# A change to a kernel

A Trainium2 kernel in Tile for eight cores. Each change is traced through the code before it is run; then its result is given, and at the end why.

## The inputs

From the reference program:

~~~python
kernel_name = 'mk_xattn_ffn_d1_seqx_r4_4e5ba6'
~~~

The reference program's inputs, by name, type and shape, before any split over the cores:

~~~text
x: bfloat16 [8, 112, 256]
ctx_768: bfloat16 [8, 375, 192]
L0_xattn_Wq: bfloat16 [256, 256]
L0_xattn_bq: bfloat16 [256]
L0_xattn_Wk: bfloat16 [192, 256]
L0_xattn_bk: bfloat16 [256]
L0_xattn_Wv: bfloat16 [192, 256]
L0_xattn_bv: bfloat16 [256]
L0_xattn_Wo: bfloat16 [256, 256]
L0_xattn_bo: bfloat16 [256]
L0_ffn_W_exp: bfloat16 [256, 1024]
L0_ffn_b_exp: bfloat16 [1024]
L0_ffn_up_weights: bfloat16 [10, 512, 2, 2]
L0_ffn_up_bias: bfloat16 [1024]
L0_ffn_down_weights: bfloat16 [10, 512, 2, 2]
L0_ffn_W_con: bfloat16 [1024, 256]
L0_ffn_b_con: bfloat16 [256]
L0_ffn_down_bias: bfloat16 [256]
~~~

## The kernel

This version passes the check below.

~~~python
import numpy as np
import ml_dtypes
import concourse.bass as bass
from concourse import masks, mybir
BF = mybir.dt.bfloat16
F32 = mybir.dt.float32
ALU = mybir.AluOpType
ACTF = mybir.ActivationFunctionType
T, D, S, CK, H, DH = 112, 256, 375, 192, 16, 16
KP, NCH = 125, 3
I32 = mybir.dt.int32
ET = mybir.EngineType
LENG = [ET.PE, ET.Activation, ET.DVE]
ENGS = {ET.PE, ET.Activation, ET.DVE, ET.Pool, ET.SP}
ALLC = ("core_a", "core_b", "hbm")
def input_shard_spec():
    return {
        "x": (ALLC, None, None),
        "ctx_768": (ALLC, None, None),
        "L0_ffn_W_exp": (None, ALLC),
        "L0_ffn_b_exp": (ALLC,),
        "L0_ffn_up_bias": (ALLC,),
    }
def _block_consts():
    c = np.zeros((128, 7 * 128 + 127), np.float32)
    b, r = np.arange(128)[:, None] // 64, np.arange(128)[:, None] % 64
    i = np.arange(128)[None, :]
    for s in range(7):
        c[:, 128 * s : 128 * s + 128] = ((i >> (s + 1)) == (r >> s)) & (((i >> s) & 1) == b)
        n = 1 << s
        c[:, 896 + n - 1 : 896 + 2 * n - 1] = (r % n) == np.arange(n)[None, :]
    return c.astype(ml_dtypes.bfloat16)
def _sel_consts():
    c = np.zeros((8, 24, 4, 28), np.float32)
    for core in range(8):
        k0, k1, k2 = core & 1, (core >> 1) & 1, core >> 2
        for i0 in range(2):
            c[core, 8 + 2 * k1 + k0, 2 * k2 + i0, i0] = 1
            c[core, 12 + 2 * k2 + k1, 2 * i0 + k0, 14 + i0] = 1
            for i1 in range(2):
                c[core, 4 + 2 * i0 + k0, 2 * k1 + i1, 2 + 2 * i1 + i0] = 1
                c[core, 12 + 4 + 2 * k2 + i0, 2 * i1 + k1, 14 + 2 + 2 * i1 + i0] = 1
                for i2 in range(2):
                    c[core, 2 * i0 + i1, 2 * k0 + i2, 6 + 4 * i2 + 2 * i1 + i0] = 1
                    c[core, 12 + 8 + 2 * i1 + i0, 2 * i2 + k2, 14 + 6 + 4 * i2 + 2 * i1 + i0] = 1
    return c.reshape(8 * 24, 112).astype(ml_dtypes.bfloat16)
SAFE = 72.0
PIECES = ((0, 48), (48, 80), (80, 112))
QUARTER = float(0x3E800000)
def kernel(tc, ins, outs):
    nc = tc.nc
    out = outs[0]
    V, A, G, PE, SP = nc.vector, nc.scalar, nc.gpsimd, nc.tensor, nc.sync
    consts = _block_consts()
    ctab = nc.inline_tensor(np.ascontiguousarray(consts[:, 0:896]), name="ctab")
    dtab = nc.inline_tensor(np.ascontiguousarray(consts[:, 896:]), name="dtab")
    stab = nc.inline_tensor(_sel_consts(), name="stab")
    with (
        tc.sbuf_pool(name="sb", bufs=1) as sb,
        tc.psum_pool(name="ps", bufs=2) as psS,
        tc.psum_pool(name="po", bufs=1) as psO,
        tc.psum_pool(name="pm", bufs=2) as psM,
        tc.psum_pool(name="pf", bufs=1) as psF,
    ):
        def pm(shape, dt=F32):
            return psM.tile(shape, dt, name="pm")
        def pf(shape, dt=F32):
            return psF.tile(shape, dt, name="pf")
        def psc_tile(p=128):
            return psS.tile([p, 2, 512], F32, name="psc")
        def st(shape, dt, name):
            return sb.tile(shape, dt, name=name)
        x_sb = st([T + 1, D], BF, "x_sb")
        ctx_sb = st([KP, NCH, CK], BF, "ctx_sb")
        cst = st([128, 896], BF, "cst")
        dlt = st([128, 127], BF, "dlt")
        sel = st([24, 112], BF, "sel")
        wq = st([128, 2, D], BF, "wq")
        wk = st([96, 2, D], BF, "wk")
        wv = st([96, 2, D], BF, "wv")
        wo4 = st([128, 4, D], BF, "wo4")
        ones = st([KP, 32], BF, "ones")
        bcol = [st([128, 2], BF, f"bcol{i}") for i in range(2)]
        b32 = [st([128, 2], F32, f"b32{i}") for i in range(2)]
        bvb = st([KP, D], BF, "bvb")
        bxb = st([T, 2, D], BF, "bxb")
        bcd = st([T, D], F32, "bcd")
        x1c = st([T, D], F32, "x1c")
        wex = st([128, 2, 128], BF, "wex")
        wexT = st([128, 257], BF, "wexT")
        wco = st([128, 8, D], BF, "wco")
        upb = st([128, 1], BF, "upb")
        upf = st([128, 1], F32, "upf")
        ubc = st([128, 1], F32, "ubc")
        ubj = st([128, 8], F32, "ubj")
        callr = st([128, 8], F32, "callr")
        w789r = st([24, 512], BF, "w789r")
        wrow = st([14, 256], BF, "wrow")
        idt = st([128, 128], BF, "idt")
        hmask = st([128, 4], BF, "hmask")
        vaug = st([KP, NCH, H, 32], BF, "vaug")
        zer = st([128, 512], BF, "zer")
        dummy = st([1, 2], F32, "dummy")
        epst = st([T, 1], F32, "epst")
        hm8 = st([128, 8], BF, "hm8")
        hmf = st([128, 4], F32, "hmf")
        qs0 = st([128, T], BF, "qs0")
        qs1 = st([128, T], BF, "qs1")
        absb = st([128, 2], BF, "absb")
        kmax = [st([128, 1], F32, f"kmax{i}") for i in range(2)]
        qmax = [st([128, 1], BF, f"qmax{i}") for i in range(2)]
        hk = [st([128, 8], BF, f"hk{i}") for i in range(2)]
        bmax = [st([KP, 1], F32, f"bmax{i}") for i in range(2)]
        shf = st([KP, 1], F32, "shf")
        scl = st([1, 2], I32, "scl")
        sreg = [A.alloc_register(f"sreg{i}") for i in range(2)]
        idb = st([T + 1, T], BF, "idb")
        flag = st([1, 1], I32, "flag")
        ident = idt[:]
        ws = (ins["L0_ffn_up_weights"], ins["L0_ffn_down_weights"])
        g_s = st([128, 257], BF, "g_s")
        g_r = st([128, 8, 257], BF, "g_r")
        u_s = st([128, 257], BF, "u_s")
        u_r = st([128, 8, 257], BF, "u_r")
        d_s = st([128, D], BF, "d_s")
        d_r = st([128, 8, D], BF, "d_r")
        y_s = st([T, D], BF, "y_s")
        y_r = st([T, 8, D], BF, "y_r")
        kT = [st([128, KP * NCH], BF, f"kT{i}") for i in range(2)]
        qb = st([128, 2, 4, T], BF, "qb")
        ctxT = st([96, 2, KP * NCH], BF, "ctxT")
        xnT = st([128, 2, T], BF, "xnT")
        lden = [st([128, 2, T], F32, f"lden{i}") for i in range(2)]
        rden = [st([128, 2, T], F32, f"rden{i}") for i in range(2)]
        attnT = st([128, 4, T], BF, "attnT")
        xn2T = st([128, 2, T], BF, "xn2T")
        gT = st([128, 8, T], BF, "gT")
        def col(i):
            return ins[i].rearrange("(k p) -> p k", k=2)
        def lnorm(src, name, after_stats=None):
            sta = st([T, 6], F32, name + "st")
            mv = st([T, 2], F32, name + "mv")
            sd = st([T, 1], F32, name + "sd")
            rs = st([T, 1], F32, name + "rs")
            o = st([T, D], BF, name + "o")
            V.bn_stats(out=sta[:], in_=src)
            V.bn_aggr(out=mv[:], in_=sta[:])
            A.activation(sd[:], mv[:, 1:2], ACTF.Ln, bias=epst[:])
            A.activation(rs[:], sd[:], ACTF.Exp, scale=-0.5)
            if after_stats:
                after_stats()
            V.tensor_scalar(out=o[:], in0=src, scalar1=mv[:, 0:1], scalar2=rs[:], op0=ALU.subtract, op1=ALU.mult)
            return o
        cctx = tc.collective(
            replica_groups=[list(range(8))],
            shared_outs=[g_r[:], u_r[:], d_r[:], y_r[:]],
            sems=3 + len(PIECES),
        )
        with tc.manual_schedule(engines=ENGS), cctx as cc:
            def rowb(n, p):
                return ins[n].rearrange("(o n) -> o n", o=1).to_broadcast([p, D])
            V.memset(zer[:], 0.0)
            V.memset(wo4[:], 0.0)
            A.dma_start(out=x_sb[0:T], in_=ins["x"][0])
            SP.dma_start(out=ctx_sb[:], in_=ins["ctx_768"][0].rearrange("(p c) d -> p c d", c=NCH))
            A.dma_start(out=wk[:], in_=ins["L0_xattn_Wk"].rearrange("(k p) n -> p k n", k=2))
            A.dma_start(out=wq[:], in_=ins["L0_xattn_Wq"].rearrange("(k p) n -> p k n", k=2))
            masks.make_identity(nc, idt[:])
            G.dma_start(out=bcol[1][:], in_=col("L0_xattn_bk"))
            G.dma_start(out=bcol[0][:], in_=col("L0_xattn_bq"))
            G.memset(idb[96 : T + 1], 1.0)
            G.tensor_copy(idb[0:T], ident[0:T, 0:T])
            pid = SP.partition_id()
            for m in range(2):
                SP.dma_start(out=wrow[7 * m : 7 * m + 7, :], in_=ws[m][0:7, bass.ds(pid * 64, 64)].rearrange("s r a b -> s (r a b)"))
            SP.dma_start(out=dlt[:], in_=dtab[:, :])
            SP.dma_start(out=cst[:], in_=ctab[:, :])
            SP.dma_start(out=wv[:], in_=ins["L0_xattn_Wv"].rearrange("(k p) n -> p k n", k=2))
            for m in range(2):
                SP.dma_start(out=w789r[12 * m : 12 * m + 12, :], in_=ws[m][7:10].rearrange("s (q p) a b -> (s q) (p a b)", q=4))
            SP.dma_start(out=sel[:], in_=stab[bass.ds(pid * 24, 24), :])
            SP.dma_start(out=bvb[:], in_=rowb("L0_xattn_bv", KP))
            SP.dma_start(out=wex[:], in_=ins["L0_ffn_W_exp"].rearrange("(k p) n -> p k n", k=2))
            SP.dma_start(out=wexT[:, 256:257], in_=ins["L0_ffn_b_exp"].rearrange("(p o) -> p o", o=1))
            SP.dma_start(out=wco[:], in_=ins["L0_ffn_W_con"].rearrange("(g p) c -> p g c", g=8))
            for j in range(4):
                SP.dma_start(
                    out=wo4[32 * j : 32 * j + 16],
                    in_=ins["L0_xattn_Wo"].rearrange("(g j d) n -> j d g n", g=4, j=4)[j],
                )
            SP.dma_start(out=x_sb[T : T + 1], in_=ins["L0_xattn_bo"].rearrange("(o n) -> o n", o=1))
            SP.dma_start(out=upb[:], in_=ins["L0_ffn_up_bias"].rearrange("(p o) -> p o", o=1))
            for i, n in enumerate(("L0_ffn_b_con", "L0_ffn_down_bias")):
                SP.dma_start(out=bxb[:, i], in_=rowb(n, T))
            V.memset(dummy[:], 1.0)
            V.memset(vaug[:, :, :, 16:32], 0.0)
            V.memset(ones[:], 1.0)
            V.memset(epst[:], 1e-5)
            def fill(n, out):
                for i in range(2 * n):
                    PE.matmul(out[:, 64 * (i % 8) : 64 * (i % 8) + 64], zer[:, 0 : out.shape[0]], zer[:, 0:64], start=True, stop=True)
            A.add_instruction(mybir.InstLoadActFuncSet(name=nc.get_next_instruction_name(), engine=ET.Activation, act_func_set_id=6))
            V.tensor_reduce(out=hmask[:], in_=idt[:].rearrange("p (s h e) -> p h s e", s=2, h=4), axis=mybir.AxisListType.XY, op=ALU.max)
            V.tensor_reduce(out=hm8[:], in_=idt[:].rearrange("p (h e) -> p h e", e=16), axis=mybir.AxisListType.X, op=ALU.max)
            V.tensor_single_scalar(out=hm8[:], in_=hm8[:], scalar=-0.25, op=ALU.mult)
            def ctx_t():
                pcs = [pm([96, NCH, 128], BF), pf([96, NCH, 128], BF)]
                for k in range(2):
                    for c in range(NCH):
                        PE.transpose(pcs[k][:, c, 0:KP], ctx_sb[:, c, 96 * k : 96 * k + 96], ident[:KP, :KP])
                ctv = ctxT[:].rearrange("p k (c n) -> p k c n", c=NCH)
                return ctv, pcs
            def kproj(g, pk, k):
                PE.matmul(pk, wk[:, k, 128 * g : 128 * g + 128], ctxT[:, k], start=(k == 0), stop=(k == 1))
            def kevac(g, pk):
                V.tensor_scalar(out=kT[g][:], in0=pk, scalar1=b32[1][:, g : g + 1], scalar2=None, op0=ALU.add)
            def qproj(g, pq):
                for k in range(2):
                    PE.matmul(pq, wq[:, k, 128 * g : 128 * g + 128], xnT[:, k], start=(k == 0), stop=(k == 1))
            def qmask0():
                for h in (2, 3):
                    A.activation(qb[:, 0, h], qs0[:], ACTF.Identity, scale=hmf[:, h : h + 1])
                G.tensor_tensor(out=qb[:, 0, 1], in0=qs0[:], in1=hmask[:, 1:2].to_broadcast([128, T]), op=ALU.mult)
                V.tensor_scalar(out=qb[:, 0, 0], in0=qs0[:], scalar1=hmf[:, 0:1], scalar2=None, op0=ALU.mult)
            def kbound(i):
                V.tensor_reduce(out=kmax[i][:], in_=kT[i][:], axis=mybir.AxisListType.X, op=ALU.max, apply_absolute_value=True)
            def khead(i):
                V.tensor_scalar(out=hk[i][:], in0=hm8[:], scalar1=kmax[i][:], scalar2=None, op0=ALU.mult)
            def qbound(g, pq):
                V.tensor_reduce(out=qmax[g][:], in_=pq[:], axis=mybir.AxisListType.X, op=ALU.max, apply_absolute_value=True)
            def bound(g, pb):
                PE.matmul(pb, qmax[g][:].to_broadcast([128, KP]), hk[g][:], start=True, stop=False)
                PE.matmul(pb, absb[:, g : g + 1].to_broadcast([128, KP]), hk[g][:], start=False, stop=True)
            def least(i, pb):
                V.tensor_reduce(out=bmax[i][:], in_=pb, axis=mybir.AxisListType.X, op=ALU.min)
            def shift():
                V.tensor_scalar(out=shf[:], in0=bmax[0][:], scalar1=SAFE, scalar2=0.0, op0=ALU.add, op1=ALU.min)
            def scale(i):
                V.tensor_scalar(out=scl[:, i : i + 1], in0=bmax[i][0:1, :], scalar1=-SAFE, scalar2=QUARTER, op0=ALU.is_ge, op1=ALU.mult)
            def vproj(c, pv):
                for k in range(2):
                    PE.matmul(pv, ctxT[:, k, KP * c : KP * c + KP], wv[:, k], start=(k == 0), stop=(k == 1))
            def vevac(c, pv):
                V.tensor_tensor(
                    out=vaug[:, c, :, 0:16],
                    in0=pv.rearrange("p (h d) -> p h d", h=H),
                    in1=bvb[:].rearrange("p (h d) -> p h d", h=H),
                    op=ALU.add,
                )
            pe, ps = {}, {}
            def scores(g, c):
                psc = psc_tile(KP)
                for q in range(2):
                    PE.matmul(
                        psc[:, q, 0:448],
                        kT[g][64 * q : 64 * q + 64, KP * c : KP * c + KP],
                        qb[64 * q : 64 * q + 64, g],
                        start=True,
                        stop=True,
                    )
                ps[g, c] = psc
            def exps(g, c):
                psc = ps[g, c]
                pexp = st([KP, 8, T], BF, f"pexp{g}{c}")
                src, dst = psc[:, :, 0:448], pexp[:].rearrange("p (q h) t -> p q (h t)", q=2)
                if g == 0 and c == 0:
                    A.activation(dst, src, ACTF.Exp, bias=shf[:], scale=0.25)
                else:
                    A.activation(dst, src, ACTF.Exp, scale=sreg[g])
                pe[g, c] = pexp
            def pvmm(g, c, po):
                for w in range(2):
                    for q in range(2):
                        for j in range(4):
                            PE.matmul(
                                po[32 * j : 32 * j + 32, w, q],
                                ones[:] if w else vaug[:, c, 8 * g + 4 * q + j],
                                pe[g, c][:, 4 * q + j],
                                start=(c == 0 and w == 0 and q == 0),
                                stop=(c == 2 and w == 1 and q == 1),
                            )
            def log_den(g):
                A.activation(lden[g][:], po[g][:, 1], ACTF.Ln)
            def inv_den(g):
                A.activation(rden[g][:], lden[g][:], ACTF.Exp, scale=-1.0)
            def norm(g):
                V.tensor_tensor(out=attnT[:, 2 * g : 2 * g + 2], in0=po[g][:, 0], in1=rden[g][:], op=ALU.mult)
            wsel = st([128, 2, 2, 7], BF, "wsel")
            wexp = st([128, 508], BF, "wexp")
            c78 = st([128, 2, 2, 2], F32, "c78")
            call = st([128, 2, 2, 4], F32, "call")
            c7s = st([128, 2, 14], F32, "c7s")
            dc = st([128, 2, 8, 128], BF, "dc")
            ta = st([128, 2, 64], F32, "ta")
            tb = st([128, 2, 64], F32, "tb")
            mfull = st([128, 2, 128], BF, "mfull")
            mdT = st([128, 128], BF, "mdT")
            xs = st([128, 256], BF, "xs")
            def pick():
                pw = pf([128, 2, 14])
                for a in range(2):
                    for b in range(2):
                        PE.matmul(
                            pw[64 * b : 64 * b + 64, a],
                            wrow[:].rearrange("s (r e) -> s r e", e=4)[:, :, 2 * a + b],
                            idt[0:14, 0:14],
                            start=(a == 0),
                            stop=(a == 1),
                        )
                V.tensor_copy(wsel[:].rearrange("p a m s -> p a (m s)"), pw[:])
            def expand(lo, hi):
                for s in range(lo, hi):
                    n = 1 << s
                    G.tensor_tensor(
                        out=wexp[:, 4 * n - 4 : 8 * n - 4].rearrange("p (m a q) -> p m a q", m=2, a=2),
                        in0=wsel[:, :, :, s].rearrange("p a m -> p m a").unsqueeze(3).to_broadcast([128, 2, 2, n]),
                        in1=dlt[:, n - 1 : 2 * n - 1].unsqueeze(1).unsqueeze(1).to_broadcast([128, 2, 2, n]),
                        op=ALU.mult,
                    )
            def compose_mm():
                pfs = pf([128, 508])
                for s in range(7):
                    n = 1 << s
                    seg = slice(4 * n - 4, 8 * n - 4)
                    PE.matmul(pfs[:, seg], cst[:, 128 * s : 128 * s + 128], wexp[:, seg], start=(s == 0), stop=(s == 6))
                return pfs
            def compose(pfs, between):
                V.tensor_copy(ta[:, :, 0:2], pfs[:, 0:4].rearrange("p (m a) -> p m a", m=2))
                cur, nxt = ta, tb
                for s in range(1, 7):
                    if s in between:
                        between[s]()
                    n = 1 << s
                    dst = mfull if s == 6 else nxt
                    V.tensor_tensor(
                        out=dst[:, :, 0 : 2 * n].rearrange("p m (a q) -> p m a q", a=2),
                        in0=cur[:, :, 0:n].unsqueeze(2).to_broadcast([128, 2, 2, n]),
                        in1=pfs[:, 4 * n - 4 : 8 * n - 4].rearrange("p (m a q) -> p m a q", m=2, a=2),
                        op=ALU.mult,
                    )
                    cur, nxt = nxt, cur
            def cross_mm():
                pcs = pf([128, 28])
                for e in range(4):
                    PE.matmul(pcs[:], w789r[:].rearrange("r (p e) -> r p e", e=4)[:, :, e], sel[:, 28 * e : 28 * e + 28], start=(e == 0), stop=(e == 3))
                return pcs
            def cross_evac(pcs):
                V.tensor_copy(c7s[:], pcs[:].rearrange("p (m v) -> p m v", m=2))
            def cross():
                G.tensor_tensor(
                    out=c78[:],
                    in0=c7s[:, :, 2:6].rearrange("p m (a g) -> p m a g", a=2),
                    in1=c7s[:, :, 0:2].unsqueeze(2).to_broadcast([128, 2, 2, 2]),
                    op=ALU.mult,
                )
                G.tensor_tensor(
                    out=call[:],
                    in0=c7s[:, :, 6:14].rearrange("p m (a g) -> p m a g", a=2),
                    in1=c78[:].rearrange("p m a g -> p m (a g)").unsqueeze(2).to_broadcast([128, 2, 2, 4]),
                    op=ALU.mult,
                )
            def diags_v():
                for g in range(8):
                    V.tensor_scalar(out=dc[:, 0, g], in0=ident, scalar1=call[:].rearrange("p m a g -> p m (a g)")[:, 0, g : g + 1], scalar2=None, op0=ALU.mult)
            def diags():
                G.tensor_tensor(
                    out=dc[:, 1],
                    in0=ident.unsqueeze(1).to_broadcast([128, 8, 128]),
                    in1=call[:].rearrange("p m a g -> p m (a g)")[:, 1].unsqueeze(2).to_broadcast([128, 8, 128]),
                    op=ALU.mult,
                )
            def wex_t0():
                pw = pm([128, 2, 128], BF)
                for k in range(2):
                    PE.transpose(pw[:, k], wex[:, k], ident)
                return pw
            def wex_t1(pw):
                V.tensor_copy(wexT[:, 0:256].rearrange("p (k n) -> p k n", k=2), pw[:])
            def gmap():
                pg = pf([128, 257])
                PE.matmul(pg[:], mfull[:, 0], wexT[:], start=True, stop=True)
                V.tensor_copy(g_s[:], pg[:])
            def ei(b):
                return 4 * (b & 1) + 2 * ((b >> 1) & 1) + (b >> 2)
            psc0, psc1 = psc_tile(), psc_tile()
            fill(20, psc0[:, 0])
            ctv, pcs = ctx_t()
            fill(3, psc0[:, 1])
            G.tensor_copy(hmf[:], hmask[:])
            G.tensor_copy(b32[1][:], bcol[1][:])
            G.tensor_copy(b32[0][:], bcol[0][:])
            xn = lnorm(x_sb[0:T], "ln1", lambda: [V.tensor_copy(ctv[:, k], pcs[k][:, :, 0:KP]) for k in range(2)])
            pk = pm([128, KP * NCH])
            px = pm([128, 2, T], BF)
            kproj(0, pk[:], 0)
            kproj(0, pk[:], 1)
            for k in range(2):
                PE.transpose(px[:, k], xn[:, 128 * k : 128 * k + 128], ident[:T, :T])
            V.tensor_copy(xnT[:], px[:])
            A.activation(kT[0][:], pk[:], ACTF.Identity, bias=b32[1][:, 0:1])
            pk1 = psc1[:, 0, 0 : KP * NCH]
            pq = [psc1[:, 1, 0:T], pm([128, T])]
            pick()
            fill(3, psc0[:, 1])
            expand(0, 3)
            qproj(0, pq[0])
            kbound(0)
            V.scalar_tensor_tensor(out=absb[:], in0=b32[0][:], scalar=-1.0, in1=b32[0][:], op0=ALU.mult, op1=ALU.max)
            A.activation(qs0[:], pq[0], ACTF.Identity, bias=b32[0][:, 0:1])
            khead(0)
            qbound(0, qs0)
            qmask0()
            expand(3, 7)
            kproj(1, pk1, 0)
            kproj(1, pk1, 1)
            A.activation(kT[1][:], pk1, ACTF.Identity, bias=b32[1][:, 1:2])
            qproj(1, pq[1][:])
            A.activation(qs1[:], pq[1][:], ACTF.Identity, bias=b32[0][:, 1:2])
            fill(4, psc0[:, 1])
            pb0 = pm([KP, 8])
            bound(0, pb0[:])
            pb = psO.tile([KP, 2, D], F32, name="po")
            least(0, pb0[:])
            shift()
            scale(0)
            scores(0, 0)
            px7 = cross_mm()
            vproj(0, pb[:, 0])
            exps(0, 0)
            A.reg_load(sreg[0], scl[:, 0:1])
            vproj(1, pb[:, 1])
            scores(0, 1)
            exps(0, 1)
            cross_evac(px7)
            kbound(1)
            qbound(1, qs1)
            khead(1)
            vevac(0, pb[:, 0])
            G.tensor_tensor(out=qb[:, 1], in0=qs1[:].unsqueeze(1).to_broadcast([128, 4, T]), in1=hmask[:].unsqueeze(2).to_broadcast([128, 4, T]), op=ALU.mult)
            cross()
            diags()
            pfs = compose_mm()
            pb2 = pm([KP, 8])
            bound(1, pb2[:])
            pw = wex_t0()
            scores(0, 2)
            exps(0, 2)
            pv2 = pm([KP, D])
            vproj(2, pv2[:])
            def unsafe_flag():
                V.tensor_scalar(out=flag[:], in0=bmax[0][0:1, :], scalar1=bmax[1][0:1, :], scalar2=-SAFE, op0=ALU.min, op1=ALU.is_lt)
            compose(pfs, {2: lambda: least(1, pb2[:]), 3: unsafe_flag, 4: lambda: scale(1), 6: lambda: wex_t1(pw)})
            A.reg_load(sreg[1], scl[:, 1:2])
            scores(1, 0)
            exps(1, 0)
            unsafe = nc.values_load(flag[0:1, 0:1], engines=LENG, min_val=0, max_val=1)
            scores(1, 1)
            exps(1, 1)
            vevac(1, pb[:, 1])
            gmap()
            n = cc.remote_dma_broadcast_einops(g_r[:], g_s[:], remote_sem=cc.sems[0], repeat="R p f -> S p R f")
            scores(1, 2)
            exps(1, 2)
            vevac(2, pv2[:])
            diags_v()
            G.tensor_copy(upf[:], upb[:])
            G.tensor_copy(
                callr[:].rearrange("p (z y x) -> p z y x", z=2, y=2),
                call[:].rearrange("p m a g -> p m (a g)")[:, 0].rearrange("p (x y z) -> p z y x", x=2, y=2),
            )
            G.tensor_tensor(out=bcd[:], in0=bxb[:, 0], in1=bxb[:, 1], op=ALU.add)
            po = [psO.tile([128, 2, 2, T], F32, name="po"), psM.tile([128, 2, 2, T], F32, name="pm")]
            pvmm(0, 0, po[0])
            pvmm(0, 1, po[0])
            pmt = pf([128, 128], BF)
            PE.transpose(pmt[:], mfull[:, 1], ident)
            V.tensor_copy(mdT[:], pmt[:])
            pvmm(0, 2, po[0])
            px1 = pm([T, D])[:]
            pX = psc_tile()[:, 0, 0:D]
            def xmm(lo, hi):
                for g in range(lo, hi):
                    PE.matmul(pX, dc[:, 1, g], wco[:, g], start=(g == 0), stop=(g == 7))
            xmm(0, 3)
            PE.matmul(px1, idb[:], x_sb[:], start=True, stop=False)
            pvmm(1, 0, po[1])
            pvmm(1, 1, po[1])
            pvmm(1, 2, po[1])
            log_den(0)
            log_den(1)
            inv_den(1)
            inv_den(0)
            norm(1)
            norm(0)
            pus = pf([128, 256])
            with tc.If(unsafe > 0):
                sc = st([T, S], F32, "sc")
                mx = st([T, 1], F32, "mx")
                pr = st([T, S], BF, "pr")
                prT = st([KP, NCH, T], BF, "prT")
                sm = st([T, 1], F32, "sm")
                for h in range(H):
                    b, q, j = h // 4, h // 4 % 2, h % 4
                    ps1 = psO.tile([T, S], F32, name="po")[:]
                    PE.matmul(ps1, qb[64 * q : 64 * q + 64, h // 8, j], kT[h // 8][64 * q : 64 * q + 64], start=True, stop=True)
                    V.tensor_scalar(out=sc[:], in0=ps1, scalar1=0.25, scalar2=1e4, op0=ALU.mult, op1=ALU.min)
                    V.tensor_single_scalar(out=sc[:], in_=sc[:], scalar=-1e4, op=ALU.max)
                    V.tensor_reduce(out=mx[:], in_=sc[:], axis=mybir.AxisListType.X, op=ALU.max)
                    V.tensor_scalar(out=sc[:], in0=sc[:], scalar1=mx[:], scalar2=None, op0=ALU.subtract)
                    A.activation(sc[:], sc[:], ACTF.Exp)
                    V.tensor_reduce(out=sm[:], in_=sc[:], axis=mybir.AxisListType.X, op=ALU.add)
                    V.reciprocal(sm[:], sm[:])
                    V.tensor_scalar(out=pr[:], in0=sc[:], scalar1=sm[:], scalar2=None, op0=ALU.mult)
                    pt1 = psO.tile([KP, NCH, 128], BF, name="po")
                    for c in range(NCH):
                        PE.transpose(pt1[:, c, 0:T], pr[:, KP * c : KP * c + KP], ident[:T, :T])
                    V.tensor_copy(prT[:], pt1[:, :, 0:T])
                    po1 = psO.tile([128, T], F32, name="po")
                    for c in range(NCH):
                        PE.matmul(po1[32 * j : 32 * j + 32], vaug[:, c, h], prT[:, c], start=(c == 0), stop=(c == 2))
                    V.tensor_copy(attnT[32 * j : 32 * j + 32, b], po1[32 * j : 32 * j + 32])
            cc.wait_inc(cc.sems[0], n, acquire=[g_r[:]])
            def usum(k):
                for r in range(8):
                    PE.matmul(pus[:, 128 * k : 128 * k + 128], g_r[:, r, 128 * k : 128 * k + 128], dc[:, 0, ei(r)], start=(r == 0 and k == 0), stop=(r == 7 and k == 1))
            usum(0)
            V.tensor_tensor_reduce(
                out=ubj[:],
                in0=g_r[:, :, 256],
                in1=callr[:],
                scale=1.0,
                scalar=upf[:],
                op0=ALU.mult,
                op1=ALU.add,
                accum_out=ubc[:],
            )
            usum(1)
            for b in range(4):
                PE.matmul(px1, attnT[:, b], wo4[:, b], start=False, stop=(b == 3))
            V.tensor_copy(u_s[:, 256:257], ubc[:])
            A.copy(u_s[:, 0:256], pus[:])
            n1 = cc.remote_dma_broadcast_einops(u_r[:], u_s[:], remote_sem=cc.sems[1], repeat="R p f -> S p R f")
            xmm(3, 8)
            xn2 = lnorm(px1, "ln2", lambda: V.tensor_copy(xs[:], pX))
            pd = pf([128, 256])
            PE.matmul(pd[:], mdT[:], xs[:], start=True, stop=True)
            A.copy(d_s[:], pd[:])
            n3 = cc.remote_dma_broadcast_einops(d_r[:], d_s[:], remote_sem=cc.sems[2], repeat="R p f -> S p R f")
            A.activation(dummy[:, 1:2], epst[0:1, :], ACTF.Gelu)
            px2 = pm([128, 2, T], BF)
            for k in range(2):
                PE.transpose(px2[:, k], xn2[:, 128 * k : 128 * k + 128], ident[:T, :T])
            V.tensor_copy(xn2T[:], px2[:])
            V.tensor_tensor(out=x1c[:], in0=px1, in1=bcd[:], op=ALU.add)
            cc.wait_inc(cc.sems[1], n1, acquire=[u_r[:]])
            cc.wait_inc(cc.sems[2], n3, acquire=[d_r[:]])
            phs = [psc_tile(), psc_tile()]
            for hh in range(2):
                PE.matmul(phs[hh][:, 0, 0:448], ident, u_r[:, 4 * hh : 4 * hh + 4, 256:257].to_broadcast([128, 4, T]), start=True, stop=False)
            py = psO.tile([T, 512], F32, name="po")
            for hh in range(2):
                for g in range(4):
                    for k in range(2):
                        PE.matmul(phs[hh][:, 0, T * g : T * g + T], u_r[:, 4 * hh + g, 128 * k : 128 * k + 128], xn2T[:, k], start=False, stop=(g == 3 and k == 1))
                A.activation(gT[:, 4 * hh : 4 * hh + 4].rearrange("p g t -> p (g t)"), phs[hh][:, 0, 0:448], ACTF.Gelu)
            py = py[:, 0:D]
            for g in range(8):
                PE.matmul(py, gT[:, g], d_r[:, g], start=(g == 0), stop=(g == 7))
            V.tensor_tensor(out=y_s[:], in0=py, in1=x1c[:], op=ALU.add)
            ns = [cc.remote_dma_broadcast_einops(y_r[a:b], y_s[a:b], remote_sem=cc.sems[3 + i], repeat="R p f -> S p R f") for i, (a, b) in enumerate(PIECES)]
            for i, (a, b) in enumerate(PIECES):
                cc.wait_inc(cc.sems[3 + i], ns[i], acquire=[y_r[a:b]])
                (SP, A, SP)[i].dma_start(out=out[:, a:b].rearrange("r p f -> p r f"), in_=y_r[a:b])
~~~

## The check

Each version is built for the chip and then run in the instruction-level simulator with its race detector on. The run must end, and the outputs must be finite and agree with the reference within bounds. A version can fail by a data race, a semaphore race, a deadlock, NaN or inf, wrong values, a read of memory that it has not written, or a refusal by the build. The simulator fills memory that was never written with NaN and refuses most reads of bytes that still belong to an earlier tile. Tile gives a tile its slot at its first write; tiles of one tag take their slots in the order in which the code first writes them, while other ready work may be reordered; a deadlock over slots is found when the kernel is built.

## Change 1, to the kernel above

~~~diff
--- before.py
+++ after.py
@@ -196,9 +196,9 @@
             V.memset(vaug[:, :, :, 16:32], 0.0)
             V.memset(ones[:], 1.0)
             V.memset(epst[:], 1e-5)
-            def fill(n, out):
-                for i in range(2 * n):
-                    PE.matmul(out[:, 64 * (i % 8) : 64 * (i % 8) + 64], zer[:, 0 : out.shape[0]], zer[:, 0:64], start=True, stop=True)
+            def fill(n, out, w=64):
+                for i in range(n):
+                    PE.matmul(out[:, w * (i % 4) : w * (i % 4) + w], zer[:, 0 : out.shape[0]], zer[:, 0:w], start=True, stop=True)
             A.add_instruction(mybir.InstLoadActFuncSet(name=nc.get_next_instruction_name(), engine=ET.Activation, act_func_set_id=6))
             V.tensor_reduce(out=hmask[:], in_=idt[:].rearrange("p (s h e) -> p h s e", s=2, h=4), axis=mybir.AxisListType.XY, op=ALU.max)
             V.tensor_reduce(out=hm8[:], in_=idt[:].rearrange("p (h e) -> p h e", e=16), axis=mybir.AxisListType.X, op=ALU.max)
@@ -240,11 +240,11 @@
             def vproj(c, pv):
                 for k in range(2):
                     PE.matmul(pv, ctxT[:, k, KP * c : KP * c + KP], wv[:, k], start=(k == 0), stop=(k == 1))
-            def vevac(c, pv):
+            def vevac(c, n, pv):
                 V.tensor_tensor(
-                    out=vaug[:, c, :, 0:16],
-                    in0=pv.rearrange("p (h d) -> p h d", h=H),
-                    in1=bvb[:].rearrange("p (h d) -> p h d", h=H),
+                    out=vaug[:, c : c + n, :, 0:16],
+                    in0=pv.rearrange("p c (h d) -> p c h d", h=H),
+                    in1=bvb[:].rearrange("p (h d) -> p h d", h=H).unsqueeze(1).to_broadcast([KP, n, H, DH]),
                     op=ALU.add,
                 )
             pe, ps = {}, {}
@@ -269,16 +269,23 @@
                     A.activation(dst, src, ACTF.Exp, scale=sreg[g])
                 pe[g, c] = pexp
             def pvmm(g, c, po):
-                for w in range(2):
-                    for q in range(2):
-                        for j in range(4):
-                            PE.matmul(
-                                po[32 * j : 32 * j + 32, w, q],
-                                ones[:] if w else vaug[:, c, 8 * g + 4 * q + j],
-                                pe[g, c][:, 4 * q + j],
-                                start=(c == 0 and w == 0 and q == 0),
-                                stop=(c == 2 and w == 1 and q == 1),
-                            )
+                for q in range(2):
+                    for j in range(4):
+                        PE.matmul(
+                            po[32 * j : 32 * j + 32, 0, q],
+                            vaug[:, c, 8 * g + 4 * q + j],
+                            pe[g, c][:, 4 * q + j],
+                            start=(c == 0 and q == 0),
+                            stop=False,
+                        )
+                for j in range(4):
+                    PE.matmul(
+                        po[32 * j : 32 * j + 32, 1],
+                        ones[:],
+                        pe[g, c][:].rearrange("p (q j) t -> p j q t", q=2)[:, j],
+                        start=False,
+                        stop=(c == 2),
+                    )
             def log_den(g):
                 A.activation(lden[g][:], po[g][:, 1], ACTF.Ln)
             def inv_den(g):
@@ -383,9 +390,10 @@
             def ei(b):
                 return 4 * (b & 1) + 2 * ((b >> 1) & 1) + (b >> 2)
             psc0, psc1 = psc_tile(), psc_tile()
+            fill(10, psc0[:, 0], 128)
             fill(20, psc0[:, 0])
             ctv, pcs = ctx_t()
-            fill(3, psc0[:, 1])
+            fill(6, psc0[:, 1])
             G.tensor_copy(hmf[:], hmask[:])
             G.tensor_copy(b32[1][:], bcol[1][:])
             G.tensor_copy(b32[0][:], bcol[0][:])
@@ -401,7 +409,7 @@
             pk1 = psc1[:, 0, 0 : KP * NCH]
             pq = [psc1[:, 1, 0:T], pm([128, T])]
             pick()
-            fill(3, psc0[:, 1])
+            fill(6, psc0[:, 1])
             expand(0, 3)
             qproj(0, pq[0])
             kbound(0)
@@ -416,7 +424,7 @@
             A.activation(kT[1][:], pk1, ACTF.Identity, bias=b32[1][:, 1:2])
             qproj(1, pq[1][:])
             A.activation(qs1[:], pq[1][:], ACTF.Identity, bias=b32[0][:, 1:2])
-            fill(4, psc0[:, 1])
+            fill(8, psc0[:, 1])
             pb0 = pm([KP, 8])
             bound(0, pb0[:])
             pb = psO.tile([KP, 2, D], F32, name="po")
@@ -435,7 +443,7 @@
             kbound(1)
             qbound(1, qs1)
             khead(1)
-            vevac(0, pb[:, 0])
+            vevac(0, 2, pb[:])
             G.tensor_tensor(out=qb[:, 1], in0=qs1[:].unsqueeze(1).to_broadcast([128, 4, T]), in1=hmask[:].unsqueeze(2).to_broadcast([128, 4, T]), op=ALU.mult)
             cross()
             diags()
@@ -453,15 +461,18 @@
             A.reg_load(sreg[1], scl[:, 1:2])
             scores(1, 0)
             exps(1, 0)
+            po = [psO.tile([128, 2, 2, T], F32, name="po")]
+            pvmm(0, 0, po[0])
+            pvmm(0, 1, po[0])
             unsafe = nc.values_load(flag[0:1, 0:1], engines=LENG, min_val=0, max_val=1)
             scores(1, 1)
             exps(1, 1)
-            vevac(1, pb[:, 1])
+            pvmm(0, 2, po[0])
+            vevac(2, 1, pv2[:].unsqueeze(1))
             gmap()
             n = cc.remote_dma_broadcast_einops(g_r[:], g_s[:], remote_sem=cc.sems[0], repeat="R p f -> S p R f")
             scores(1, 2)
             exps(1, 2)
-            vevac(2, pv2[:])
             diags_v()
             G.tensor_copy(upf[:], upb[:])
             G.tensor_copy(
@@ -469,21 +480,18 @@
                 call[:].rearrange("p m a g -> p m (a g)")[:, 0].rearrange("p (x y z) -> p z y x", x=2, y=2),
             )
             G.tensor_tensor(out=bcd[:], in0=bxb[:, 0], in1=bxb[:, 1], op=ALU.add)
-            po = [psO.tile([128, 2, 2, T], F32, name="po"), psM.tile([128, 2, 2, T], F32, name="pm")]
-            pvmm(0, 0, po[0])
-            pvmm(0, 1, po[0])
             pmt = pf([128, 128], BF)
             PE.transpose(pmt[:], mfull[:, 1], ident)
             V.tensor_copy(mdT[:], pmt[:])
-            pvmm(0, 2, po[0])
             px1 = pm([T, D])[:]
             pX = psc_tile()[:, 0, 0:D]
             def xmm(lo, hi):
                 for g in range(lo, hi):
                     PE.matmul(pX, dc[:, 1, g], wco[:, g], start=(g == 0), stop=(g == 7))
+            po.append(pm([128, 2, 2, T]))
+            pvmm(1, 0, po[1])
             xmm(0, 3)
             PE.matmul(px1, idb[:], x_sb[:], start=True, stop=False)
-            pvmm(1, 0, po[1])
             pvmm(1, 1, po[1])
             pvmm(1, 2, po[1])
             log_den(0)
~~~

### Trace

1. The diff hunk by hunk.
 - `fill` gains `w` and runs `n` matmuls of `w` columns at `w * (i % 4)`. It reads `zer` and writes the psc slots.
 - `vevac(c, n, pv)` adds the bias for `n` chunks at once into `vaug[:, c : c + n, :, 0:16]`.
 - `pvmm` keeps eight V matmuls and folds eight denominator matmuls into four, each covering both q.
 - The fill calls change: a new `fill(10, psc0[:, 0], 128)`, and counts 6, 6 and 8.
 - `vevac(0, 2, pb[:])` replaces `vevac(0, ...)`, and the later `vevac(1, ...)` is gone.
 - `po[0]` (tag po) with `pvmm(0, 0)` and `pvmm(0, 1)` moves up behind `exps(1, 0)`. `pvmm(0, 2)` moves behind `exps(1, 1)`, followed by `vevac(2, 1, pv2[:].unsqueeze(1))`.
 - `po[1]` (tag pm) is now created after `px1`, and `pvmm(1, 0)` precedes `xmm(0, 3)`.
 - No semaphore or collective line changes.

2. Fills. With w=128, i=0 writes columns 0:128, i=3 writes 384:512, and i=9 writes 128:256. All stay inside the 512 fp32 of one bank. `zer` is [128, 512], so `zer[:, 0:128]` is in range for both operands, and `V.memset(zer[:], 0.0)` writes it first. With w=64 the columns reach only 256. psc0 is not read for a result, so fewer columns lose nothing. The range closes on `w * (i % 4) + w` ≤ 512.

3. `vevac` shapes. For `vevac(0, 2, pb[:])`, in0 is [125, 2, 256] seen as [125, 2, 16, 16]. The bias is broadcast to [125, 2, 16, 16], and the output is `vaug[:, 0:2, :, 0:16]` of the same shape. There is one PSUM input and one SBUF input on VectorE, as the Trainium skill's PSUM page allows. Are both halves of pb written by then? `vproj(0, pb[:, 0])` and `vproj(1, pb[:, 1])` both precede the call. The second start clears bits only, not the first half's data, and the first group has ended by then. The two halves closed by that call are chunks 0 and 1; chunk 2 remains for the later call.

4. `pvmm` layout. For j the moving operand is `pexp` viewed as (q j) t, with j taken: [125, 2, 112], q stepping 4*112 elements. The output `po[32j:32j+32, 1]` is [32, 2, 112], 224 columns. The stationary operand is `ones` [125, 32]. The tile is 4*112*4 = 1792 bytes, one bank. Is an accumulation lost? For c=0, q=0, each j has start on its own 32-partition quadrant. The q=1 and denominator columns then have clear bits and overwrite, and c=1 and c=2 add. Later starts are all false for those quadrants. The sums are those of the old sixteen matmuls.

5. Tag po has one slot. `pb` holds it until `vevac(0, 2, pb[:])`, which now reads both halves before `po[0]` is first written. No later line touches pb, since `vevac(1, pb[:, 1])` was removed. So `po[0]`'s first write waits only on an instruction earlier in program order, and no slot cycle arises here.

6. Tag pm has two slots. Before this section they hold `pw` (wex_t0) and `pv2`. `pw` is freed by `wex_t1(pw)` inside `compose`, and `pv2` by `vevac(2, 1, ...)`. First writes then come in the order `po[1]` (`pvmm(1, 0)`), then `px1` (the idb matmul). The `px1` tile() call is earlier, but the slot goes at first write. `po[1]` takes one slot and `px1` the other. Both predecessors end before those writes in program order, and `px2` later takes `po[1]`'s slot after `norm(1)`. No cycle.

7. Who writes what the moved `pvmm` calls read? `pvmm(0, 0)` and `pvmm(0, 1)` read `vaug[:, 0]`, `vaug[:, 1]`, `pe[0, 0]` and `pe[0, 1]`. The chunks come from `vevac(0, 2, pb[:])`, well above; the exps are above too. These two close.

8. `pvmm(0, 2, po[0])` reads `vaug[:, 2, 8 * g + 4 * q + j]`, all 32 columns, for heads 0 to 7. It also reads `pe[0, 2]`, which is written by `exps(0, 2)`. Which line writes chunk 2's columns 0:16? The memset covers `vaug[:, :, :, 16:32]`, so columns 16:32 only. `vevac(0, 2, ...)` covers chunks 0 and 1. The only writer of chunk 2 is `vevac(2, 1, pv2[:].unsqueeze(1))`, and it stands on the line after `pvmm(0, 2, po[0])`.

9. Could the dependency tracking still put the write first? Dependencies follow the order in which the code emits accesses. The PE read comes first, so the VectorE write becomes write-after-read and is made to wait for the matmuls. In the old code `vevac(2, pv2[:])` came before `pvmm(0, 2, po[0])`, giving a read after the write. The change turns that edge around. So on every schedule the eight V matmuls of group 0, chunk 2 load 16 stationary columns each from SBUF never written, which the simulator holds as NaN. The access is ordered, so it is not a race.

10. What follows. If the read were let through, po[0][:, 0] would be NaN, and `norm(0)` would carry it into `attnT` and on to the output. Group 1 is sound: `pvmm(1, 2)` comes after the vevac. `gmap` and the broadcast are untouched.

11. Weighing. Fills, shapes, accumulation bits and slots hold. The one fault is certain: `pvmm(0, 2, po[0])` reads `vaug[:, 2, 0:8, 0:16]` before its sole writer. The first event should be that read of unwritten memory, with NaN spreading as its consequence. The forecast is a failure as a never-written read, with NaN as the nearest other label.

Verdict before the run: it reads memory that it has not written, or goes out of bounds (chance of passing: 3 in 100).

### Result

The version read memory that it had not written, or went out of bounds.

~~~text
concourse.bass_interp.WorkerFailure: Worker process crashed during simulation: 1 (exit code 1), 2 (exit code 1), 3 (exit code 1), 4 (exit code 1), 5 (exit code 1), 6 (exit code 1), 7 (exit code 1), 8 (exit code 1)
Worker 1 raised RuntimeError: Attempt to read data for sbuf tensor vaug_139 (id: 36) accessed memory that's partially uninitialized
(The other workers' errors are in this exception's `raised`, and on stderr.)
~~~

## Trying a fix

Step 8 found this fault: `pvmm(0, 2, po[0])` reads `vaug[:, 2]` before `vevac(2, 1, pv2[:].unsqueeze(1))`, its only writer for columns 0:16. The message's "partially uninitialized" `vaug_139` fits, since the memset wrote columns 16:32. A repair must put that write first; swapping the two lines keeps the early group 0 matmuls.

~~~diff
--- before.py
+++ after.py
@@ -468,6 +468,6 @@
             scores(1, 1)
             exps(1, 1)
+            vevac(2, 1, pv2[:].unsqueeze(1))
             pvmm(0, 2, po[0])
-            vevac(2, 1, pv2[:].unsqueeze(1))
             gmap()
             n = cc.remote_dma_broadcast_einops(g_r[:], g_s[:], remote_sem=cc.sems[0], repeat="R p f -> S p R f")
~~~

With the swap, chunk 2 of `vaug` is written before group 0 reads it, and group 1 reads it later still. `vproj(2, pv2[:])` precedes both lines, so the evacuation has its input. Shapes and tile counts stay as they are. The remaining risk is a second fault hidden by the first, in the pm slots around `po[1]` and `px1` or in the four-dimensional `vevac` and strided `pexp` operands; both look sound, so a pass is likely. Chance of passing: 88 in 100.

The patched version passed the check.

The run confirms that writing chunk 2 of `vaug` first cures the fault; the patched version was not run on a chip. The patch keeps every part of the change and gives up the head start of `pvmm(0, 2, po[0])`, which must now wait for the `vevac` on VectorE. Another place to mend is the `vevac` itself, which could stand just behind `compose`, since `vproj(2, pv2[:])` precedes that.

## Why change 1 failed

Dependencies follow emission order. A read waits for no write emitted after it, and a later write to the same bytes waits for the read. The result bears this out. Before the change, all three `vevac` calls stood ahead of the first `pvmm`, so no slice of `vaug` could be read unwritten.

A chip would be harmed: the matmuls would multiply whatever bytes SBUF held, and `norm(0)` would carry the sums into `attnT`.

The trace in hindsight. The forecast was right, and steps 8 and 9 decided it: the missing writer, and the write-after-read that makes it no race.

Step 10 says too much where it calls all of `po[0][:, 0]` NaN: only the first 16 partitions of each 32 would be, since stationary columns 16:32 hold the zeros of the memset. The verdict does not rest on that.

The result settles the doubt between an unwritten read and NaN: the run stopped at the read. The patched version passed with the fills, the wider `vevac`, the folded denominators and the slot order left as the change made them.

To carry over. When a matmul that reads a buffer filled slice by slice is moved earlier, find the writer of exactly the slice and columns it reads, and check that this writer is emitted before it; a memset of other columns of the same tile does not count.
